# A change to a kernel

A Trainium2 kernel in raw Bass. Each change is traced through the code before it is run; then its result is given, and at the end why.

## The inputs

From the reference program:

~~~python
kernel_name = 'mk_decoder_preln_d1_seqx_r8_ec7f9f'
~~~

The reference program's inputs, by name, type and shape:

~~~text
x: float32 [32, 64, 256]
ctx_1024: float32 [32, 64, 128]
L0_attn_wq: float32 [256, 256]
L0_attn_wk: float32 [256, 256]
L0_attn_wv: float32 [256, 256]
L0_attn_wo: float32 [256, 256]
L0_attn_gq: float32 [256]
L0_attn_gk: float32 [256]
L0_attn_gv: float32 [256]
L0_attn_go: float32 [256]
L0_xattn_Wq: float32 [256, 2048]
L0_xattn_Wk: float32 [128, 2048]
L0_xattn_Wv: float32 [128, 2048]
L0_xattn_Wo: float32 [2048, 256]
L0_xattn_gq: float32 [128]
L0_xattn_gk: float32 [128]
L0_ffn_router_w: float32 [8, 256]
L0_ffn_gate_w: float32 [8, 688, 256]
L0_ffn_up_w: float32 [8, 688, 256]
L0_ffn_down_w: float32 [8, 256, 688]
~~~

## The kernel

This version passes the check below. Parts that the changes do not touch are left out, as marked.

~~~python
import concourse.bass as bass
from concourse import mybir
from contextlib import ExitStack
import math
F32 = mybir.dt.float32
F16 = mybir.dt.float16
BF16 = mybir.dt.bfloat16
I32 = mybir.dt.int32
U32 = mybir.dt.uint32
U16 = mybir.dt.uint16
ALU = mybir.AluOpType
ACT = mybir.ActivationFunctionType
AX = mybir.AxisListType
B, S, C = 32, 64, 256
P = 128
NT = B * S // P
NCH = C // P
# ... lines 18 to 20 left out
QKV = 3
MAGIC = 12582912.0
LN_EPS = 1e-5
IDENT, ONES, SAMEB, POS, PICK0, PICK1, BEFORE, CONSTS = 0, 128, 256, 384, 448, 576, 704, 832
# ... lines 25 to 27 left out
        self.engine, self.semaphore, self.count = engine, semaphore, 0
# ... lines 29 to 43 left out
W_UP = 64.0
NE, FF = 8, 688
FT = -(-FF // P)
FL = FF - (FT - 1) * P
GU, DH = NCH * FF, FT // 2 * C
CHUNK = GU + DH
def self_attention(nc, sem, dram, x_sb, cst, ao, arena):
    ctx = ExitStack()
    sb = lambda n, s, d: ctx.enter_context(nc.sbuf_tensor(n, s, d))
    pb = lambda n, s, d: ctx.enter_context(nc.psum_tensor(n, s, d))
    with ctx:
# ... lines 55 to 63 left out
        gains = sb("gains", [P, QKV, C], F32)
# ... lines 65 to 86 left out
        mx = [sb(f"mx{i}", [P, H1], F32) for i in range(2)]
        pT = [sb(f"pT{i}", [P, H1 // 2, P], F32) for i in range(2)]
        vb = [sb(f"vb{i}", [P, H1 // 2, 2, 2, D1], F32) for i in range(2)]
        den = [sb(f"den{i}", [P, H1], F32) for i in range(2)]
        rden = [sb(f"rden{i}", [P, H1], F32) for i in range(2)]
        banks = [pb(f"bank{i}", [P, 512], F32) for i in range(8)]
# ... lines 93 to 106 left out
        rows_done, mx_done, den_done = sem("rows_done"), sem("mx_done"), sem("den_done")
        s_done, s_read, sub_done, exp_done = sem("scores_done"), sem("scores_read"), sem("sub_done"), sem("exp_done")
        p_done, p_copied, v_done, v_copied = sem("p_transposed"), sem("pT_ready"), sem("v_done"), sem("v_ready")
        o_done, o_read = sem("o_done"), sem("o_read")
# ... lines 111 to 118 left out
        def tile_there(t, ahead=0):
            return not isinstance(t, int) or 0 <= t + ahead < NT
        with nc.Block() as block:
# ... lines 122 to 216 left out
                def attend(t, r):
                    if tile_there(t):
                        act.wait_ge(p_done, t + 1)
                        for k in range(2):
                            nc.scalar.copy(pT[r][:, k * 4:k * 4 + 4, :], banks[4 + k][:, :].rearrange("p (a b) -> p a b", a=4)).then_inc(p_copied, 1)
                    if tile_there(t, 3):
                        highs(t + 3, r ^ 1)
                    if tile_there(t):
                        values(t, r)
                    if tile_there(t, 1):
                        act.wait_ge(sub_done, t + 2)
                        nc.scalar.activation(sp[r ^ 1][:, :, :], sp[r ^ 1][:, :, :], ACT.Exp, scale=deq[:, 0, bass.ds(t + 1, 1)]).then_inc(exp_done, 1)
                    if tile_there(t, 2):
                        split(t + 2, r)
# ... lines 231 to 233 left out
            def _(dve):
# ... lines 235 to 310 left out
                def scores(t, r, first):
                    dve.wait_ge(s_done, t + 1)
                    if not first:
                        dve.wait_ge(p_done, t - 1)
                        dve.wait_ge(sub_done, t)
                    for k in range(2):
                        nc.vector.tensor_tensor(sp[r][:, k * 8:k * 8 + 8, :], banks[k][:, :].rearrange("p (h s) -> p h s", h=8),
                                                ak[:, bass.ds(t, 1), :].to_broadcast([P, 8, S]), ALU.mult).then_inc(s_read, 1)
                    dve.wait_ge(s_read, t * 2 + 2)
                    nc.vector.tensor_reduce(mx[r][:, :], sp[r][:, :, :], AX.X, ALU.max).then_inc(mx_done, 1)
                    dve.wait_ge(mx_done, t + 1)
                    nc.vector.tensor_tensor(sp[r][:, :, :], sp[r][:, :, :], mx[r][:, :].unsqueeze(2).to_broadcast([P, H1, S]), ALU.subtract).then_inc(sub_done, 1)
# ... lines 323 to 329 left out
                def outputs(t, r):
                    dve.wait_ge(o_done, t + 1)
                    dve.wait_ge(den_done, t * 2 + 2)
                    for b in range(2):
                        rows = slice(S * b, S * b + S)
# ... lines 335 to 337 left out
                def attend(t, r):
                    if tile_there(t, 2):
                        lows(t + 2, r)
                    if tile_there(t, 1):
                        scores(t + 1, r ^ 1, first=isinstance(t, int) and t < 1)
                    if tile_there(t):
                        sums(t, r, first=isinstance(t, int) and t < 2)
                    if tile_there(t, -1):
                        outputs(t - 1, r ^ 1)
                attention_rounds(dve, attend, -2, NT + 1)
            @block.tensor
            def _(pe):
# ... lines 350 to 382 left out
                def project(t):
                    for j in range(2):
                        for m in range(NM):
                            for k in range(NCH):
                                last = nc.tensor.matmul(banks[2 + j][:, m * P:(m + 1) * P], w_pad[:, j * NCH + k, m * HPR:(m + 1) * HPR].rearrange("p h a d -> p (h a d)"),
                                                        xT[:, j * NCH + k, bass.ds(t * P, P)], start=(k == 0), stop=(k == NCH - 1))
                    last.then_inc(qk_done, 1)
                def scores(t, r, first):
                    pe.wait_ge(qk_low, t * 2 + 2)
                    if not first:
                        pe.wait_ge(s_read, t * 2)
                    for j in range(HPR):
                        rows = slice(32 * j, 32 * j + 32)
                        if j >= 2:
                            pe.wait_ge(rows_done, t * 2 + j - 1)
                        for m in range(NM):
                            for b in range(2):
                                n = j // 2 * NM + m
                                for k_part in (k_high, k_low):
                                    last = nc.tensor.matmul(banks[j % 2][S * b:S * b + S, n * S:(n + 1) * S],
                                                            q_both[r][rows, m, b * S:b * S + S], k_part[r][rows, m, b * S:b * S + S],
                                                            start=(k_part is k_high), stop=(k_part is k_low))
                        if j < 2:
                            last.then_inc(rows_done, 1)
                    last.then_inc(s_done, 1)
# ... lines 408 to 427 left out
                def attend(t, r):
                    later = not isinstance(t, int) or t > 0
                    if tile_there(t):
                        if later:
                            pe.wait_ge(p_copied, t * 2)
                        probs(t, r)
                    if tile_there(t, 3):
                        if not isinstance(t, int) or t > -3:
                            pe.wait_ge(qk_low, t * 2 + 6)
                        project(t + 3)
                    if tile_there(t):
                        if later:
                            pe.wait_ge(v_copied, t * 4)
                        values(t)
                    if tile_there(t, 2):
                        scores(t + 2, r, first=isinstance(t, int) and t == -2)
                    if tile_there(t):
                        if later:
                            pe.wait_ge(o_read, t * 2)
                        outputs(t, r)
                attention_rounds(pe, attend, -3, NT)
H2, D2, CC = 16, 128, 128
NG, GT = 4, 4
GN = GT * P
H_UP, CTX_UP, P_UP = 4.0, 16.0, 1024.0
def attention_output(nc, sem, dram, x_sb, cst, ao, hT, wq, wk, wvo, cT, ck):
    ctx = ExitStack()
    sb = lambda n, s, d: ctx.enter_context(nc.sbuf_tensor(n, s, d))
    pb = lambda n, s, d: ctx.enter_context(nc.psum_tensor(n, s, d))
    with ctx:
# ... lines 458 to 464 left out
        identh = sb("identh_o", [P, P], F16)
# ... lines 466 to 483 left out
        banks = [pb(f"obank{i}", [P, 512], F32) for i in range(8)]
# ... lines 485 to 491 left out
        with nc.Block() as block:
# ... lines 493 to 515 left out
            def _(act):
# ... lines 517 to 551 left out
                with act.Fori(0, NT // 2) as i:
                    act.wait_ge(ht_done, i * 2 + 2)
                    nc.scalar.copy(hT[:, :, bass.ds(i * 2 * P + P, P)], banks[1][:, :].bitcast(F16)[:, 0:4 * P].rearrange("p (j n) -> p j n", n=P)).then_inc(hT_ready, 1)
            @block.vector
            def _(dve):
                c = Chain(dve, step)
                nc.vector.tensor_copy(ident16[:, :], cst[:, IDENT:IDENT + P]).then_inc(id_ready, 1)
                nc.vector.tensor_copy(identh[:, :], cst[:, IDENT:IDENT + P]).then_inc(id_ready, 1)
                def value_lows(first, end):
                    for n in range(first, end):
                        dve.wait_ge(vo_high, n + 1)
                        nc.vector.scalar_tensor_tensor(out=wvo[:, 1, 2 * n:2 * n + 2, :].rearrange("p h o -> p (h o)"), in0=banks[4 + n % 4][:, :], scalar=W_UP,
                                                       in1=wvo[:, 0, 2 * n:2 * n + 2, :].rearrange("p h o -> p (h o)"), op0=ALU.mult, op1=ALU.subtract).then_inc(vo_low, 1)
                token_stats(nc, c, ao, stats, mv)
                c.link(nc.vector.tensor_tensor(ms[:, :], mv[:, :, 0], mv[:, :, 0], ALU.mult))
                nc.vector.tensor_tensor(ms[:, :], ms[:, :], mv[:, :, 1], ALU.add).then_inc(stats_ready, 1)
                dve.wait_ge(in_w, 16)
                nc.vector.tensor_reduce(w_abs[:, :], wo_raw[:, :, :], AX.XY, ALU.add, apply_absolute_value=True).then_inc(wabs_ready, 1)
# ... lines 570 to 576 left out
                nc.vector.tensor_scalar(wo_raw[:, :, :], wo_raw[:, :, :], -1.0, MAGIC, ALU.max, ALU.add).then_inc(w_rounded, 1)
# ... lines 578 to 587 left out
                nc.vector.tensor_scalar(ao[:, :, :], ao[:, :, :], -128.0, MAGIC, ALU.max, ALU.add).then_inc(y_rounded, 1)
                with dve.Fori(0, NT // 4) as i:
                    for r in range(2):
                        dve.wait_ge(out_done, i * 2 + r + 1)
                        for a in range(2):
                            xs = x_sb[:, bass.ds(i * 4 + (2 * r + a), 1), :].rearrange("p a c -> p (a c)")
                            nc.vector.scalar_tensor_tensor(out=xs, in0=banks[2 + r][:, a * C:(a + 1) * C], scalar=deq[:, bass.ds(i * 4 + (2 * r + a), 1)],
                                                           in1=xs, op0=ALU.mult, op1=ALU.add).then_inc(x_ready, 1)
# ... lines 596 to 608 left out
                nc.vector.tensor_tensor(hp[:, :, 1, :], ao[:, :, :], hp[:, :, 0, :], ALU.subtract).then_inc(hl_ready, 1)
                value_lows(4, H2 // 2)
                with dve.Fori(0, NT // 2) as i:
                    dve.wait_ge(ht_done, i * 2 + 1)
                    nc.vector.tensor_copy(hT[:, :, bass.ds(i * 2 * P, P)], banks[0][:, :].bitcast(F16)[:, 0:4 * P].rearrange("p (j n) -> p j n", n=P)).then_inc(hT_even, 1)
            @block.tensor
            def _(pe):
                pe.wait_ge(wabs_ready, 1)
                nc.tensor.matmul(banks[2][:, 0:1], cst[:, ONES:ONES + P], w_abs[:, :], start=True, stop=True).then_inc(wsum_ready, 1)
# ... lines 618 to 629 left out
                def turn(u, r):
                    for a in range(2):
                        for k in range(NCH):
                            last = nc.tensor.transpose(banks[r][:, :].bitcast(BF16)[:, (a * NCH + k) * P:(a * NCH + k + 1) * P],
                                                       z[:, bass.ds(u * 2 + a, 1), k * P:(k + 1) * P].rearrange("p a c -> p (a c)"), ident16[:, :])
                    last.then_inc(zt_done, 1)
                def project(u, r, first=False):
                    pe.wait_ge(zT_ready, u + 1)
                    if not first:
                        pe.wait_ge(x_ready, (u - 1) * 2)
                    for a in range(2):
                        for k in range(NCH):
                            last = nc.tensor.matmul(banks[2 + r][:, a * C:(a + 1) * C], zT[:, r, a, k, :], wo_int[:, k, :], start=(k == 0), stop=(k == NCH - 1))
                    last.then_inc(out_done, 1)
                turn(0, 0)
                turn(1, 1)
                project(0, 0, first=True)
                turn(2, 0)
                project(1, 1, first=True)
                with pe.Fori(1, NT // 4 - 1) as i:
                    turn(i * 2 + 1, 1)
                    project(i * 2, 0)
                    turn(i * 2 + 2, 0)
                    project(i * 2 + 1, 1)
                turn(NT // 2 - 1, 1)
                project(NT // 2 - 2, 0)
                project(NT // 2 - 1, 1)
                value_weights(4, H2 // 2)
                pe.wait_ge(hl_ready, 1)
                pe.wait_ge(zT_ready, NT // 2)
                def turn_h(t, r):
                    for j in range(2):
                        for k in range(NCH):
                            n = j * NCH + k
                            last = nc.tensor.transpose(banks[r][:, :].bitcast(F16)[:, n * P:(n + 1) * P], hp[:, bass.ds(t, 1), j, k * P:(k + 1) * P].rearrange("p a c -> p (a c)"), identh[:, :])
                    last.then_inc(ht_done, 1)
                turn_h(0, 0)
                turn_h(1, 1)
                with pe.Fori(1, NT // 2) as i:
                    pe.wait_ge(hT_even, i)
                    turn_h(i * 2, 0)
# ... lines 671 to 716 stand in the diff
            def _(sp):
                sp.dma_start(gains[:, 0:1], dram["gq2"].rearrange("(p a) -> p a", a=1)).then_inc(g_in, 16)
# ... lines 719 to 929 stand in the diff
FH = FF // 2
HID_UP = 16.0
NCHUNK = 4
BIG = 1e30
TOK = CONSTS + 8 + NE + NSLOT
TILE = TOK + 1
COL = TILE + TOP * NT
PICKH = COL + P
def experts(nc, sem, dram, x_sb, cst, ao, arena, out):
    ctx = ExitStack()
    sb = lambda n, s, d: ctx.enter_context(nc.sbuf_tensor(n, s, d))
    pb = lambda n, s, d: ctx.enter_context(nc.psum_tensor(n, s, d))
    EIDX, SIDX = CONSTS + 8, CONSTS + 8 + NE
    TE = NT * NE
    with ctx:
        wgu = sb("wgu", [P, NE, GW], F16)
        wd = arena[:, :].bitcast(F16).rearrange("p (e n) -> p e n", e=NE)
        spare = arena[:, 3 * 2 * DH:]
        hp = spare[:, 0:NT * C].bitcast(F16).rearrange("p (t c) -> p t c", t=NT)
        small = spare[:, NT * C:]
        NJ = TOP * NT
        hits = small[:, 5 * TE:5 * TE + NJ * NSLOT // 2].bitcast(BF16).rearrange("p (a n) -> p a n", a=NJ)
        names_of = small[:, 5 * TE + NJ * NSLOT // 2:5 * TE + 3 * NJ * NSLOT // 2].bitcast(BF16).rearrange("p (a v n) -> p a v n", a=NJ, v=2)
        place_of = ao[:, 0:NT // 2, :].rearrange("p t c -> p (t c)").bitcast(BF16).rearrange("p (a q) -> p a q", a=NJ)
        shares_of = ao[:, NT // 2:, :].rearrange("p t c -> p (t c)").bitcast(BF16)[:, 0:NJ * 3 * NSLOT].rearrange("p (a v n) -> p a v n", a=NJ, v=3)
# ... lines 955 to 977 left out
        identh = sb("f_identh", [P, P], F16)
# ... lines 979 to 986 left out
        at = [sb(f"f_at{i}", [P, 1], U32) for i in range(2)]
# ... lines 988 to 1016 left out
        def slot_there(n, ahead=0):
# ... lines 1018 to 1020 left out
        with nc.Block() as block:
            @block.sync
            def _(sp):
# ... lines 1024 to 1037 left out
                for k in range(TOP * NCHUNK):
# ... lines 1039 to 1041 left out
                    first = 1 + j * NT * P + c * NT // NCHUNK * P
                    sp.dma_start(got[k % 4], dram["token_out"][first:first + NT // NCHUNK * P, :].rearrange("(t p) c -> p t c", p=P)).then_inc(got_in[k % 4], 16)
# ... lines 1044 to 1112 left out
            def _(dve):
# ... lines 1114 to 1180 left out
                for k in range(4):
                    part = slice(k * NJ // 4, (k + 1) * NJ // 4)
# ... lines 1183 to 1220 left out
                for k in range(TOP * NCHUNK):
                    xs = x_sb[:, k // TOP * NT // NCHUNK:(k // TOP + 1) * NT // NCHUNK, :]
# ... lines 1223 to 1227 left out
            def _(pe):
# ... lines 1229 to 1266 left out
                def gate_up(r, n):
# ... lines 1268 to 1272 left out
                    for g, bank in ((0, psg), (1, psu)):
                        for c in range(2):
                            terms = [(k, a, b) for k in range(NCH) for a, b in ((0, 0), (0, 1), (1, 0))]
                            for j, (k, a, b) in enumerate(terms):
                                at = ((g * 2 + a) * NCH + k) * FF + c * FH
# ... lines 1278 to 1280 left out
                def down(r, n):
# ... lines 1282 to 1286 left out
                    for f in range(FT):
                        rows = P if f < FT - 1 else FL
                        for a, b in ((0, 0), (0, 1), (1, 0)):
                            at = ((f // 3 * 2 + b) * 3 + f % 3) * C
# ... lines 1291 to 1327 left out
def decoder(nc, dram, out):
    ctx = ExitStack()
    with ctx:
        sem = lambda n: ctx.enter_context(nc.semaphore(n))
        sb = lambda n, s, d: ctx.enter_context(nc.sbuf_tensor(n, s, d))
        x_sb = sb("x_sb", [P, NT, C], F32)
        cst = sb("cst", [P, PICKH + 64], F32)
        ao = sb("ao", [P, NT, C], F32)
# ... lines 1336 to 1341 left out
        half = NT * C
        hT = arena[:, 0:half].bitcast(F16).rearrange("p (j n) -> p j n", j=2 * NCH)
        wq = arena[:, half:2 * half].bitcast(F16).rearrange("p (l k n) -> p l k n", l=2, k=NCH)
        wvo = arena[:, 2 * half:].bitcast(F16).rearrange("p (l h n) -> p l h n", l=2, h=H2)
        with nc.sbuf_tensor("wk", [P, 2, H2 * D2], F16) as wk, nc.sbuf_tensor("cT", [P, 2, NT * P], F16) as cT, nc.sbuf_tensor("ck", [P, 2, NT // 2, 2, 2 * CC], F16) as ck:
# ... lines 1347 to 1384 left out
~~~

## The check

Each version is built for the chip and then run in the instruction-level simulator with its race detector on. The run must end, and the outputs must be finite and agree with the reference within bounds. A version can fail by a data race, a semaphore race, a deadlock, NaN or inf, wrong values, a read of memory that it has not written, or a refusal by the build. The simulator fills memory that was never written with NaN and refuses most reads of bytes that still belong to an earlier tile.

## Change 1, to the kernel above

~~~diff
--- before.py
+++ after.py
@@ -671,46 +671,46 @@
                     pe.wait_ge(hT_ready, i)
                     turn_h(i * 2 + 1, 1)
 SCORE_SCALE = D2 ** 0.5 / (H_UP * W_UP * W_UP)
-NPART = 4
+NU = H2 // 2
 RW = GT * S
 def cross_attention(nc, sem, over, dram, x_sb, cst, ao, hT, wq, wk, wvo, cT, ck):
     ctx = ExitStack()
     sb = lambda n, s, d: ctx.enter_context(nc.sbuf_tensor(n, s, d))
     pb = lambda n, s, d: ctx.enter_context(nc.psum_tensor(n, s, d))
     with ctx:
-        q_hl = sb("q_hl", [P, 2, H2, GN], F16)
-        k_hl = sb("k_hl", [P, 2, H2, GN], F16)
-        rec_k = ao[:, :, :].rearrange("p h (t s) -> p h t s", t=GT)
+        q32 = sb("q32", [P, H2, GN], F32)
+        k32 = sb("k32", [P, H2, GN], F32)
+        rec_k = ao[:, :, :]
         rec_q = sb("rec_q", [P, GT, 32], F32)
-        log_q = sb("log_q", [P, P], F32)
-        lq_done, lq_turned = sem("x_lq_done"), sem("x_lq_turned")
-        gains = sb("x_gains", [P, 5], F32)
-        log_done = sem("x_log_done")
-        sqq = [sb(f"sqq{i}", [P, GN], F32) for i in range(2)]
-        sqk = [sb(f"sqk{i}", [P, GN], F32) for i in range(2)]
-        sc = [sb(f"x_sc{i}", [P, GT, S], F32) for i in range(2)]
-        pf = [sb(f"x_pf{i}", [P, GT, S], F32) for i in range(2)]
-        mx = [sb(f"x_mx{i}", [P, GT], F32) for i in range(2)]
-        den = [sb(f"x_den{i}", [P, GT], F32) for i in range(2)]
-        rden = [sb(f"x_rden{i}", [P, GT], F32) for i in range(2)]
-        p_hl = [sb(f"x_p{i}", [P, 2, GT * S], F16) for i in range(2)]
-        pT = [sb(f"x_pT{i}", [P, 2, 2, P], F16) for i in range(2)]
+        turn_q = sb("turn_q", [P, P], F32)
+        eps = sb("x_eps", [P, 1], F32)
+        gains = sb("x_gains", [P, 3], F32)
+        work = sb("x_work", [P, 4, GN], F32)
+        sqq, sqk = [work[:, i] for i in (0, 1)], [work[:, i] for i in (2, 3)]
+        sc = [work[:, i].rearrange("p (a s) -> p a s", s=S) for i in (0, 1)]
+        pf = [work[:, i].rearrange("p (a s) -> p a s", s=S) for i in (2, 3)]
+        mx = [sb(f"x_mx{i}", [P, 2 * GT], F32) for i in range(2)]
+        den = [sb(f"x_den{i}", [P, 2 * GT], F32) for i in range(2)]
+        rden = [sb(f"x_rden{i}", [P, 2 * GT], F32) for i in range(2)]
+        p_hl = [sb(f"x_p{i}", [P, 2, GN], F16) for i in range(2)]
+        pT = sb("x_pT", [P, 2, 2, 2, P], F16)
         o_hl = [sb(f"x_o{i}", [P, 2, GN], F16) for i in range(2)]
         identh = sb("x_identh", [P, P], F16)
         ck_now = sb("ck_now", [P, 2, 2, 2, 2 * CC], F16)
-        ck_ready = sem("x_ck_ready")
-        banks = [pb(f"xbank{i}", [P, 512], F32) for i in range(8)]
-        mx_done = sem("x_mx_done")
-        g_in, g_ready = sem("x_gains_in"), sem("x_gain_ready")
-        q_done, k_done, sq_done, high_done, ql_done, kl_done, ss_done = (sem("x_" + n) for n in ("q_done", "k_done", "sq_done", "high_done", "ql_done", "kl_done", "ss_done"))
-        s_done, s_read, sub_done, exp_done, den_done, pf_done, ph_done, pl_done = (sem("x_" + n) for n in ("s_done", "s_read", "sub_done", "exp_done", "den_done", "pf_done", "ph_done", "pl_done"))
-        t_done, pT_done, o_done, oh_done, ol_done, acc_done, x_done, rec_done = (sem("x_" + n) for n in ("t_done", "pT_done", "o_done", "oh_done", "ol_done", "acc_done", "x_done", "rec_done"))
-        def rounds(engine, h_first, h_last, body, g):
-            with engine.Fori(h_first // 2, (h_last + 1) // 2) as i:
-                for r in range(2):
-                    body(i * 2 + r, r, g * H2 + i * 2 + r)
-        def there(h, ahead):
-            return not isinstance(h, int) or 0 <= h + ahead < H2
+        qb = [pb(f"xbank_q{i}", [P, 512], F32) for i in range(2)]
+        ob = pb("xbank_o", [P, 4, 512], F32)
+        acc = [pb(f"xbank_a{i}", [P, 512], F32) for i in range(2)]
+        g_in, g_ready, ck_ready = sem("x_gains_in"), sem("x_gain_ready"), sem("x_ck_ready")
+        q_done, k_done, sq_done, ss_done = (sem("x_" + n) for n in ("q_done", "k_done", "sq_done", "ss_done"))
+        q_kept, k_kept, root_done, rk_done = (sem("x_" + n) for n in ("q_kept", "k_kept", "root_done", "rk_done"))
+        lq_done, lq_turned, rq_done, rqk_done = (sem("x_" + n) for n in ("lq_done", "lq_turned", "rq_done", "rqk_done"))
+        s_done, s_read, mx_done, sub_done, exp_done, sum_done, den_done, rden_done = (sem("x_" + n) for n in ("s_done", "s_read", "mx_done", "sub_done", "exp_done", "sum_done", "den_done", "rden_done"))
+        pf_done, ph_done, pl_done, t_done, pT_done = (sem("x_" + n) for n in ("pf_done", "ph_done", "pl_done", "t_done", "pT_done"))
+        o_done, oh_done, ol_done, acc_done, x_done = (sem("x_" + n) for n in ("o_done", "oh_done", "ol_done", "acc_done", "x_done"))
+        def pair_there(u):
+            return 0 <= u < NU
+        def head_there(h):
+            return 0 <= h < H2
         nc.clear_and_free_semaphores(over)
         with nc.Block() as block:
             @block.sync
@@ -719,211 +719,235 @@
                 sp.dma_start(gains[:, 1:2], dram["gk2"].rearrange("(p a) -> p a", a=1)).then_inc(g_in, 16)
             @block.gpsimd
             def _(pool):
-                def probabilities(h, r, n):
-                    if there(h, 1):
-                        pool.wait_ge(ph_done, n + 2)
-                        nc.gpsimd.tensor_tensor(p_hl[r ^ 1][:, 1, :], pf[r ^ 1][:, :, :].rearrange("p t s -> p (t s)"), p_hl[r ^ 1][:, 0, :], ALU.subtract).then_inc(pl_done, 1)
+                def both_norms(u, g):
+                    rk = rec_k[:, 2 * u:2 * u + 2, :].rearrange("p h (t s) -> p h t s", s=S)
+                    rq = rec_q[:, :, 2 * u:2 * u + 2].rearrange("p t h -> p h t").unsqueeze(3).to_broadcast([P, 2, GT, S])
+                    nc.gpsimd.tensor_tensor(rk, rk, rq, ALU.mult).then_inc(rqk_done, 1)
+                def softmax(u, g):
+                    if pair_there(u + 1):
+                        n = g * NU + u + 1
+                        r = (u + 1) % 2
+                        pool.wait_ge(rden_done, n + 1)
+                        if u >= 1:
+                            pool.wait_ge(ph_done, n - 1)
+                        nc.gpsimd.tensor_tensor(pf[r], sc[r], rden[r][:, :].unsqueeze(2).to_broadcast([P, 2 * GT, S]), ALU.mult).then_inc(pf_done, 1)
+                    if pair_there(u + 3) and u >= -1:
+                        both_norms(u + 3, g)
+                    if pair_there(u + 1):
+                        pool.wait_ge(ph_done, n + 1)
+                        pool.wait_ge(pf_done, n + 1)
+                        nc.gpsimd.tensor_tensor(p_hl[r][:, 1, :], pf[r].rearrange("p a s -> p (a s)"), p_hl[r][:, 0, :], ALU.subtract).then_inc(pl_done, 1)
                 with pool.Fori(0, NG) as g:
                     pool.wait_ge(x_done, g * 2 + 1)
                     for l in range(2):
                         nc.gpsimd.tensor_copy(ck_now[:, l], ck[:, l, bass.ds(g * 2, 2)]).then_inc(ck_ready, 1)
-                    probabilities(-1, 1, g * H2 - 1)
-                    rounds(pool, 0, H2 - 3, probabilities, g)
-                    for h in (H2 - 2, H2 - 1):
-                        probabilities(h, h % 2, g * H2 + h)
+                    pool.wait_ge(rq_done, g + 1)
+                    pool.wait_ge(rk_done, g * H2 + H2)
+                    both_norms(0, g)
+                    both_norms(1, g)
+                    for u in range(-1, NU):
+                        softmax(u, g)
             @block.scalar
             def _(act):
-                def heads(h, r, n):
-                    act.wait_ge(q_done, n + 1)
-                    nc.scalar.activation(sqq[r][:, :], banks[r][:, :], ACT.Square, scale=1.0 / (H_UP * W_UP)).then_inc(sq_done, 1)
-                    nc.scalar.copy(q_hl[:, 0, bass.ds(h, 1), :].rearrange("p a n -> p (a n)"), banks[r][:, :]).then_inc(high_done, 1)
-                    act.wait_ge(k_done, n + 1)
-                    nc.scalar.activation(sqk[r][:, :], banks[2 + r][:, :], ACT.Square, scale=1.0 / (CTX_UP * W_UP)).then_inc(sq_done, 1)
-                    nc.scalar.activation(k_hl[:, 0, bass.ds(h, 1), :].rearrange("p a n -> p (a n)"), banks[2 + r][:, :], ACT.Copy, scale=gains[:, 2:3]).then_inc(high_done, 1)
-                def logs(h, r, n):
-                    act.wait_ge(ss_done, n + 1)
-                    nc.scalar.activation(rec_k[:, bass.ds(h, 1)].rearrange("p a t s -> p (a t s)"), banks[4 + r][:, 0:RW], ACT.Ln, bias=gains[:, 3:4]).then_inc(log_done, 1)
-                def query_logs():
-                    nc.scalar.activation(log_q[:, :], banks[7][:, 0:P], ACT.Ln, bias=gains[:, 3:4]).then_inc(lq_done, 1)
-                def query_norms(g):
-                    act.wait_ge(lq_turned, g + 1)
-                    nc.scalar.activation(rec_q[:, :, :].rearrange("p t h -> p (t h)"), banks[7][:, P:2 * P], ACT.Exp, scale=-0.5, bias=gains[:, 4:5]).then_inc(rec_done, 1)
-                def key_norms(g, part):
-                    if part == 0:
-                        act.wait_ge(log_done, g * H2 + H2)
-                    rk = rec_k[:, part * H2 // NPART:(part + 1) * H2 // NPART]
-                    nc.scalar.activation(rk, rk, ACT.Exp, scale=-0.5).then_inc(rec_done, 1)
-                def softmax(h, r, n):
-                    if there(h, -1):
-                        act.wait_ge(t_done, n)
-                        nc.scalar.copy(pT[r ^ 1][:, :, :, :].rearrange("p l a n -> p (l a n)"), banks[2 + (r ^ 1)][:, :].bitcast(F16)[:, 0:4 * P]).then_inc(pT_done, 1)
-                    if there(h, -2):
-                        act.wait_ge(o_done, n - 1)
-                        nc.scalar.mul(o_hl[r][:, 0, :], banks[4 + r][:, :], 1.0 / P_UP).then_inc(oh_done, 1)
-                    if there(h, 2):
-                        act.wait_ge(sub_done, n + 3)
-                        for t in range(GT):
-                            nc.scalar.activation(sc[r][:, t, :], sc[r][:, t, :], ACT.Exp, scale=rec_q[:, t, bass.ds(h + 2, 1)],
-                                                 accum_out=den[r][:, t:t + 1]).then_inc(exp_done, 1)
-                    if there(h, 1):
-                        act.wait_ge(pf_done, n + 2)
-                        nc.scalar.copy(p_hl[r ^ 1][:, 0, :], pf[r ^ 1][:, :, :].rearrange("p t s -> p (t s)")).then_inc(ph_done, 1)
-                def heads_and_logs(h, r, n):
-                    heads(h, r, n)
-                    logs(h - 1, r ^ 1, n - 1)
-                act.wait_ge(g_ready, 4)
+                def heads(h, g):
+                    n, r = g * H2 + h, h % 2
+                    act.wait_ge(q_kept, n + 1)
+                    if h >= 2:
+                        act.wait_ge(ss_done, n - 1)
+                    nc.scalar.activation(sqq[r], q32[:, h, :], ACT.Square, scale=1.0 / (H_UP * W_UP)).then_inc(sq_done, 1)
+                    act.wait_ge(k_kept, n + 1)
+                    nc.scalar.activation(sqk[r], ob[:, r, :], ACT.Square, scale=1.0 / (CTX_UP * W_UP)).then_inc(sq_done, 1)
+                def key_root(h, g):
+                    act.wait_ge(ss_done, g * H2 + h + 1)
+                    nc.scalar.activation(rec_k[:, h, :], ob[:, 2 + h % 2, 0:RW], ACT.Sqrt, bias=eps[:, :]).then_inc(root_done, 1)
+                def out_high(h, g):
+                    act.wait_ge(o_done, g * H2 + h + 1)
+                    nc.scalar.mul(o_hl[h % 2][:, 0, :].rearrange("p (b n) -> p b n", b=2), ob[:, h % 2 * 2:h % 2 * 2 + 2, 0:RW], 1.0 / P_UP).then_inc(oh_done, 1)
+                def softmax(u, g):
+                    if head_there(2 * u - 1):
+                        out_high(2 * u - 1, g)
+                    if pair_there(u + 1):
+                        n, r = g * NU + u + 1, (u + 1) % 2
+                        act.wait_ge(pf_done, n + 1)
+                        if u >= 1:
+                            act.wait_ge(t_done, n - 1)
+                        nc.scalar.copy(p_hl[r][:, 0, :], pf[r].rearrange("p a s -> p (a s)")).then_inc(ph_done, 1)
+                    if pair_there(u):
+                        act.wait_ge(t_done, g * NU + u + 1)
+                        nc.scalar.copy(pT[:, :, :, :, :].rearrange("p e l a n -> p (e l a n)"), qb[1][:, :].bitcast(F16)).then_inc(pT_done, 1)
+                    if pair_there(u + 2):
+                        act.wait_ge(sub_done, g * NU + u + 3)
+                        nc.scalar.activation(sc[u % 2], sc[u % 2], ACT.Exp).then_inc(exp_done, 1)
+                    if pair_there(u):
+                        out_high(2 * u, g)
+                act.wait_ge(g_ready, 3)
                 with act.Fori(0, NG) as g:
-                    heads(0, 0, g * H2)
-                    heads_and_logs(1, 1, g * H2 + 1)
-                    rounds(act, 2, H2 - 1, heads_and_logs, g)
-                    logs(H2 - 1, 1, g * H2 + H2 - 1)
-                    query_logs()
-                    for h in (-2, -1, 0, 1):
-                        key_norms(g, h + 2)
-                        if h == -2:
-                            query_norms(g)
-                            act.wait_ge(rec_done, g * (1 + NPART) + 2)
-                        softmax(h, h % 2, g * H2 + h)
-                    rounds(act, 2, H2 - 3, softmax, g)
-                    for h in range(H2 - 2, H2 + 2):
-                        softmax(h, h % 2, g * H2 + h)
+                    for h in range(H2):
+                        heads(h, g)
+                        if h:
+                            key_root(h - 1, g)
+                    key_root(H2 - 1, g)
+                    nc.scalar.activation(turn_q[:, :], acc[1][:, 0:P], ACT.Sqrt, bias=eps[:, :]).then_inc(root_done, 1)
+                    for u in range(-2, NU + 1):
+                        softmax(u, g)
             @block.vector
             def _(dve):
                 dve.wait_ge(g_in, 32)
                 nc.vector.scalar_tensor_tensor(out=gains[:, 2:3], in0=gains[:, 0:1], scalar=1.0 / CTX_UP, in1=gains[:, 1:2], op0=ALU.mult, op1=ALU.mult).then_inc(g_ready, 1)
                 nc.vector.tensor_copy(identh[:, :], cst[:, IDENT:IDENT + P]).then_inc(g_ready, 1)
-                nc.vector.memset(gains[:, 3:4], D2 * LN_EPS).then_inc(g_ready, 1)
-                nc.vector.memset(gains[:, 4:5], math.log(SCORE_SCALE)).then_inc(g_ready, 1)
-                dve.wait_ge(g_ready, 4)
-                def heads(h, r, n):
-                    dve.wait_ge(high_done, n * 2 + 1)
-                    nc.vector.tensor_tensor(q_hl[:, 1, bass.ds(h, 1), :].rearrange("p a n -> p (a n)"), banks[r][:, :],
-                                            q_hl[:, 0, bass.ds(h, 1), :].rearrange("p a n -> p (a n)"), ALU.subtract).then_inc(ql_done, 1)
-                    dve.wait_ge(high_done, n * 2 + 2)
-                    nc.vector.scalar_tensor_tensor(out=k_hl[:, 1, bass.ds(h, 1), :].rearrange("p a n -> p (a n)"), in0=banks[2 + r][:, :], scalar=gains[:, 2:3],
-                                                   in1=k_hl[:, 0, bass.ds(h, 1), :].rearrange("p a n -> p (a n)"), op0=ALU.mult, op1=ALU.subtract).then_inc(kl_done, 1)
-                def softmax(h, r, n):
-                    if there(h, 2):
-                        dve.wait_ge(s_done, n + 3)
-                        if not isinstance(h, int) or h >= 0:
-                            dve.wait_ge(pf_done, n + 1)
-                        for b in range(2):
-                            rows = slice(b * S, b * S + S)
-                            nc.vector.tensor_tensor(sc[r][rows, :, :], banks[r][rows, :].rearrange("p (t b s) -> p t b s", t=GT, b=2)[:, :, b, :],
-                                                    rec_k[rows, bass.ds(h + 2, 1)].rearrange("p a t s -> p (a t) s"), ALU.mult).then_inc(s_read, 1)
-                        dve.wait_ge(s_read, n * 2 + 6)
-                        nc.vector.tensor_reduce(mx[r][:, :], sc[r][:, :, :], AX.X, ALU.max).then_inc(mx_done, 1)
-                        dve.wait_ge(mx_done, n + 3)
-                        nc.vector.tensor_tensor(sc[r][:, :, :], sc[r][:, :, :], mx[r][:, :].unsqueeze(2).to_broadcast([P, GT, S]), ALU.subtract).then_inc(sub_done, 1)
-                    if there(h, 1):
-                        dve.wait_ge(exp_done, n * GT + 2 * GT)
-                        nc.vector.reciprocal(rden[r ^ 1][:, :], den[r ^ 1][:, :]).then_inc(den_done, 1)
-                        dve.wait_ge(den_done, n + 2)
-                        if not isinstance(h, int) or h >= 1:
-                            dve.wait_ge(pl_done, n)
-                        nc.vector.scalar_tensor_tensor(out=pf[r ^ 1][:, :, :], in0=sc[r ^ 1][:, :, :], scalar=P_UP, in1=rden[r ^ 1][:, :].unsqueeze(2).to_broadcast([P, GT, S]),
-                                                       op0=ALU.mult, op1=ALU.mult).then_inc(pf_done, 1)
-                    if there(h, -2):
-                        dve.wait_ge(oh_done, n - 1)
-                        nc.vector.scalar_tensor_tensor(out=o_hl[r][:, 1, :], in0=banks[4 + r][:, :], scalar=1.0 / P_UP, in1=o_hl[r][:, 0, :],
-                                                       op0=ALU.mult, op1=ALU.subtract).then_inc(ol_done, 1)
+                nc.vector.memset(eps[:, :], D2 * LN_EPS).then_inc(g_ready, 1)
+                dve.wait_ge(g_ready, 3)
+                def key_norm(h, g):
+                    dve.wait_ge(root_done, g * (H2 + 1) + h + 1)
+                    nc.vector.reciprocal(rec_k[:, h, :], rec_k[:, h, :]).then_inc(rk_done, 1)
+                def heads(h, g):
+                    n, r = g * H2 + h, h % 2
+                    dve.wait_ge(q_done, n + 1)
+                    nc.vector.tensor_copy(q32[:, h, :], qb[r][:, :]).then_inc(q_kept, 1)
+                    dve.wait_ge(k_done, n + 1)
+                    nc.vector.tensor_scalar(k32[:, h, :], ob[:, r, :], gains[:, 2:3], None, ALU.mult).then_inc(k_kept, 1)
+                def query_norms(g):
+                    key_norm(H2 - 1, g)
+                    dve.wait_ge(root_done, g * (H2 + 1) + H2 + 1)
+                    nc.vector.reciprocal(turn_q[:, :], turn_q[:, :]).then_inc(lq_done, 1)
+                    dve.wait_ge(lq_turned, g + 1)
+                    nc.vector.tensor_scalar(rec_q[:, :, :].rearrange("p t h -> p (t h)"), acc[1][:, P:2 * P], SCORE_SCALE, None, ALU.mult).then_inc(rq_done, 1)
+                def out_low(h, g):
+                    dve.wait_ge(oh_done, g * H2 + h + 1)
+                    nc.vector.scalar_tensor_tensor(out=o_hl[h % 2][:, 1, :].rearrange("p (b n) -> p b n", b=2), in0=ob[:, h % 2 * 2:h % 2 * 2 + 2, 0:RW], scalar=1.0 / P_UP,
+                                                   in1=o_hl[h % 2][:, 0, :].rearrange("p (b n) -> p b n", b=2), op0=ALU.mult, op1=ALU.subtract).then_inc(ol_done, 1)
+                def softmax(u, g):
+                    if head_there(2 * u - 1):
+                        out_low(2 * u - 1, g)
+                    if pair_there(u + 2):
+                        n, r = g * NU + u + 2, u % 2
+                        dve.wait_ge(s_done, n + 1)
+                        dve.wait_ge(rqk_done, n + 1)
+                        if u >= 0:
+                            dve.wait_ge(pf_done, n - 1)
+                        nc.vector.tensor_tensor(sc[r].rearrange("p a s -> p (a s)"), qb[0][:, :], rec_k[:, 2 * u + 4:2 * u + 6, :].rearrange("p h c -> p (h c)"), ALU.mult).then_inc(s_read, 1)
+                        dve.wait_ge(s_read, n + 1)
+                        nc.vector.tensor_reduce(mx[r][:, :], sc[r], AX.X, ALU.max).then_inc(mx_done, 1)
+                        dve.wait_ge(mx_done, n + 1)
+                        nc.vector.tensor_tensor(sc[r], sc[r], mx[r][:, :].unsqueeze(2).to_broadcast([P, 2 * GT, S]), ALU.subtract).then_inc(sub_done, 1)
+                        dve.wait_ge(exp_done, n + 1)
+                        nc.vector.tensor_reduce(den[r][:, :], sc[r], AX.X, ALU.add).then_inc(sum_done, 1)
+                        dve.wait_ge(sum_done, n + 1)
+                        nc.vector.reciprocal(den[r][:, :], den[r][:, :]).then_inc(den_done, 1)
+                        dve.wait_ge(den_done, n + 1)
+                        nc.vector.tensor_scalar(rden[r][:, :], den[r][:, :], P_UP, None, ALU.mult).then_inc(rden_done, 1)
+                    if pair_there(u):
+                        out_low(2 * u, g)
                 dve.sem_inc(x_done, 1)
                 with dve.Fori(0, NG) as g:
-                    rounds(dve, 0, H2 - 1, heads, g)
-                    dve.wait_ge(rec_done, g * (1 + NPART) + 1)
-                    for h in (-2, -1, 0, 1):
-                        softmax(h, h % 2, g * H2 + h)
-                    rounds(dve, 2, H2 - 3, softmax, g)
-                    for h in range(H2 - 2, H2 + 2):
-                        softmax(h, h % 2, g * H2 + h)
+                    for h in range(H2):
+                        heads(h, g)
+                        if h:
+                            key_norm(h - 1, g)
+                    query_norms(g)
+                    for u in range(-2, NU + 1):
+                        softmax(u, g)
                     dve.wait_ge(acc_done, g + 1)
                     for a in range(2):
                         xs = x_sb[:, bass.ds(g * GT + 2 * a, 2), :].rearrange("p a c -> p (a c)")
-                        nc.vector.scalar_tensor_tensor(out=xs, in0=banks[6 + a][:, :], scalar=1.0 / (CTX_UP * W_UP), in1=xs, op0=ALU.mult, op1=ALU.add).then_inc(x_done, 1)
+                        nc.vector.scalar_tensor_tensor(out=xs, in0=acc[a][:, :], scalar=1.0 / (CTX_UP * W_UP), in1=xs, op0=ALU.mult, op1=ALU.add).then_inc(x_done, 1)
             @block.tensor
             def _(pe):
-                def heads(g):
-                    def project(h, r, n, first=False):
-                        if not first:
-                            pe.wait_ge(ql_done, n - 1)
-                            pe.wait_ge(kl_done, n - 1)
-                        terms = [(k, a, b) for k in range(NCH) for a, b in ((0, 0), (0, 1), (1, 0))]
-                        for j, (k, a, b) in enumerate(terms):
-                            last = nc.tensor.matmul(banks[r][:, :], wq[:, a, k, h * D2:(h + 1) * D2], hT[:, b * NCH + k, bass.ds(g * GN, GN)], start=(j == 0), stop=(j == len(terms) - 1))
-                        last.then_inc(q_done, 1)
+                def project(h, g):
+                    n, r = g * H2 + h, h % 2
+                    if h >= 2:
+                        pe.wait_ge(q_kept, n - 1)
+                        pe.wait_ge(k_kept, n - 1)
+                    terms = [(k, a, b) for k in range(NCH) for a, b in ((0, 0), (0, 1), (1, 0))]
+                    for j, (k, a, b) in enumerate(terms):
+                        last = nc.tensor.matmul(qb[r][:, :], wq[:, a, k, h * D2:(h + 1) * D2], hT[:, b * NCH + k, bass.ds(g * GN, GN)], start=(j == 0), stop=(j == len(terms) - 1))
+                    last.then_inc(q_done, 1)
+                    for j, (a, b) in enumerate(((0, 0), (0, 1), (1, 0))):
+                        last = nc.tensor.matmul(ob[:, r, :], wk[:, a, h * D2:(h + 1) * D2], cT[:, b, bass.ds(g * GN, GN)], start=(j == 0), stop=(j == 2))
+                    last.then_inc(k_done, 1)
+                def squares(h, g):
+                    n, r = g * H2 + h, h % 2
+                    pe.wait_ge(sq_done, n * 2 + 2)
+                    if h == 0:
+                        pe.wait_ge(x_done, g * 2 + 1)
+                    if h >= 2:
+                        pe.wait_ge(root_done, g * (H2 + 1) + h - 1)
+                    for t in range(GT):
+                        nc.tensor.matmul(acc[1][32 * t:32 * t + 32, 0:P], cst[:, PICKH + 31 - h:PICKH + 63 - h], sqq[r][:, t * P:(t + 1) * P], start=(h == 0), stop=(h == H2 - 1))
+                    for b in range(2):
+                        last = nc.tensor.matmul(ob[b * S:b * S + S, 2 + r, 0:RW], cst[:, ONES:ONES + S],
+                                                sqk[r].rearrange("p (t b s) -> p t b s", b=2, s=S)[:, :, b, :], start=True, stop=True)
+                    last.then_inc(ss_done, 1)
+                def turn_norms(g):
+                    pe.wait_ge(lq_done, g + 1)
+                    nc.tensor.transpose(acc[1][:, P:2 * P], turn_q[:, :], cst[:, IDENT:IDENT + P]).then_inc(lq_turned, 1)
+                def scores(u, g):
+                    if u:
+                        pe.wait_ge(s_read, g * NU + u)
+                    else:
+                        pe.wait_ge(q_kept, g * H2 + H2)
+                        pe.wait_ge(k_kept, g * H2 + H2)
+                    for e in range(2):
+                        for t in range(GT):
+                            for b in range(2):
+                                at = slice(t * P + b * S, t * P + b * S + S)
+                                last = nc.tensor.matmul(qb[0][b * S:b * S + S, e * RW + t * S:e * RW + t * S + S], q32[:, 2 * u + e, at], k32[:, 2 * u + e, at], start=True, stop=True)
+                    last.then_inc(s_done, 1)
+                def turn_p(u, g):
+                    pe.wait_ge(pl_done, g * NU + u + 1)
+                    for e in range(2):
+                        for l in range(2):
+                            for a in range(2):
+                                n = (e * 2 + l) * 2 + a
+                                last = nc.tensor.transpose(qb[1][:, :].bitcast(F16)[:, n * P:(n + 1) * P], p_hl[u % 2][:, l, e * RW + a * P:e * RW + (a + 1) * P], identh[:, :])
+                    last.then_inc(t_done, 1)
+                def attend(h, g):
+                    pe.wait_ge(pT_done, g * NU + h // 2 + 1)
+                    if h == 0:
+                        pe.wait_ge(ck_ready, g * 2 + 2)
+                        pe.wait_ge(rk_done, g * H2 + H2)
+                    for a in range(2):
+                        for b in range(2):
+                            for j, (l, m) in enumerate(((0, 0), (0, 1), (1, 0))):
+                                for half in range(2):
+                                    rows = slice(half * S, half * S + S)
+                                    at = (2 * a + b) * S
+                                    last = nc.tensor.matmul(ob[:, h % 2 * 2 + half, at:at + S], ck_now[rows, l, a, half, b * CC:(b + 1) * CC],
+                                                            pT[rows, h % 2, m, a, b * S:b * S + S], start=(j == 0), stop=(j == 2))
+                    last.then_inc(o_done, 1)
+                def project_out(h, g):
+                    pe.wait_ge(ol_done, g * H2 + h + 1)
+                    if h == 0:
+                        pe.wait_ge(rq_done, g + 1)
+                    for t in range(GT):
+                        at = (t % 2 * 2 + t // 2) * P
                         for j, (a, b) in enumerate(((0, 0), (0, 1), (1, 0))):
-                            last = nc.tensor.matmul(banks[2 + r][:, :], wk[:, a, h * D2:(h + 1) * D2], cT[:, b, bass.ds(g * GN, GN)], start=(j == 0), stop=(j == 2))
-                        last.then_inc(k_done, 1)
-                    def squares(h, r, n, first=False):
-                        pe.wait_ge(sq_done, n * 2 + 2)
-                        if h == 0:
-                            pe.wait_ge(x_done, g * 2 + 1)
-                        if not first:
-                            pe.wait_ge(log_done, n - 1)
-                        for t in range(GT):
-                            nc.tensor.matmul(banks[7][32 * t:32 * t + 32, 0:P], cst[:, PICKH + 31 - h:PICKH + 63 - h], sqq[r][:, t * P:(t + 1) * P], start=(h == 0), stop=(h == H2 - 1))
-                        for b in range(2):
-                            last = nc.tensor.matmul(banks[4 + r][b * S:b * S + S, 0:RW], cst[:, ONES:ONES + S],
-                                                    sqk[r][:, :].rearrange("p (t b s) -> p t b s", b=2, s=S)[:, :, b, :], start=True, stop=True)
-                        last.then_inc(ss_done, 1)
+                            last = nc.tensor.matmul(acc[t // 2][:, (t % 2) * C:(t % 2 + 1) * C], o_hl[h % 2][:, a, at:at + P], wvo[:, b, h, :],
+                                                    start=(h == 0 and j == 0 and t % 2 == 0), stop=(h == H2 - 1 and j == 2), skip_group_check=True)
+                    if h == H2 - 1:
+                        last.then_inc(acc_done, 1)
+                def softmax(u, g):
+                    if pair_there(u + 2):
+                        scores(u + 2, g)
+                    if pair_there(u):
+                        turn_p(u, g)
+                    for e in range(2):
+                        if head_there(2 * u - 2 + e):
+                            project_out(2 * u - 2 + e, g)
+                        if pair_there(u):
+                            attend(2 * u + e, g)
+                pe.wait_ge(g_ready, 3)
+                with pe.Fori(0, NG) as g:
                     for h in range(H2 + 1):
                         if h < H2:
-                            project(h, h % 2, g * H2 + h, first=h < 2)
+                            project(h, g)
                         if h:
-                            squares(h - 1, (h - 1) % 2, g * H2 + h - 1, first=h < 3)
-                def turn_norms(g):
-                    pe.wait_ge(lq_done, g + 1)
-                    nc.tensor.transpose(banks[7][:, P:2 * P], log_q[:, :], cst[:, IDENT:IDENT + P]).then_inc(lq_turned, 1)
-                def softmax(h, r, n):
-                    if there(h, -1):
-                        pe.wait_ge(pl_done, n)
-                        for l in range(2):
-                            for a in range(2):
-                                last = nc.tensor.transpose(banks[2 + (r ^ 1)][:, :].bitcast(F16)[:, (l * 2 + a) * P:(l * 2 + a + 1) * P], p_hl[r ^ 1][:, l, a * P:(a + 1) * P], identh[:, :])
-                        last.then_inc(t_done, 1)
-                    if there(h, 2):
-                        if not isinstance(h, int) or h >= 0:
-                            pe.wait_ge(s_read, n * 2 + 2)
-                        else:
-                            pe.wait_ge(log_done, n - h + H2)
-                            pe.wait_ge(ql_done, n - h + H2)
-                            pe.wait_ge(kl_done, n - h + H2)
-                        for t in range(GT):
-                            for j, (a, b) in enumerate(((0, 0), (0, 1), (1, 0))):
-                                last = nc.tensor.matmul(banks[r][:, t * P:(t + 1) * P], q_hl[:, a, bass.ds(h + 2, 1), t * P:(t + 1) * P].rearrange("p a n -> p (a n)"),
-                                                        k_hl[:, b, bass.ds(h + 2, 1), t * P:(t + 1) * P].rearrange("p a n -> p (a n)"), start=(j == 0), stop=(j == 2))
-                        last.then_inc(s_done, 1)
-                    if there(h, -3):
-                        start = h == 3 if isinstance(h, int) else False
-                        pe.wait_ge(ol_done, n - 2)
-                        for t in range(GT):
-                            for j, (a, b) in enumerate(((0, 0), (0, 1), (1, 0))):
-                                last = nc.tensor.matmul(banks[6 + t // 2][:, (t % 2) * C:(t % 2 + 1) * C], o_hl[r ^ 1][:, a, t * P:(t + 1) * P],
-                                                        wvo[:, b, bass.ds(h - 3, 1), :].rearrange("p a n -> p (a n)"),
-                                                        start=(start and j == 0 and t % 2 == 0), stop=(isinstance(h, int) and h == H2 + 2 and j == 2), skip_group_check=True)
-                    if isinstance(h, int) and h == H2 + 2:
-                        last.then_inc(acc_done, 1)
-                    if there(h, -1):
-                        pe.wait_ge(pT_done, n)
-                        for a in range(2):
-                            for p2 in range(2):
-                                for b in range(2):
-                                    cols = slice((a * 2 + p2) * P + b * S, (a * 2 + p2) * P + b * S + S)
-                                    for j, (l, m) in enumerate(((0, 0), (0, 1), (1, 0))):
-                                        last = nc.tensor.matmul(banks[4 + (r ^ 1)][:, cols], ck_now[:, l, a, p2, b * CC:(b + 1) * CC],
-                                                                pT[r ^ 1][:, m, a, b * S:b * S + S], start=(j == 0), stop=(j == 2))
-                        last.then_inc(o_done, 1)
-                pe.wait_ge(g_ready, 4)
-                with pe.Fori(0, NG) as g:
-                    heads(g)
-                    pe.wait_ge(ck_ready, g * 2 + 2)
-                    for h in (-2, -1, 0, 1, 2):
-                        softmax(h, h % 2, g * H2 + h)
-                        if h == -2:
-                            turn_norms(g)
-                    pe.wait_ge(rec_done, g * (1 + NPART) + 2)
-                    for h in range(3, H2 + 3):
-                        softmax(h, h % 2, g * H2 + h)
+                            squares(h - 1, g)
+                    scores(0, g)
+                    turn_norms(g)
+                    scores(1, g)
+                    for u in range(NU + 1):
+                        softmax(u, g)
 TOP = 2
 NSLOT = (TOP * NT * P + NE * (P - 1)) // P
 GW = 2 * 2 * GU
~~~

### Trace

1. Hunks in order.
 - Constants: `NPART` goes, `NU = H2 // 2` = 8 arrives; RW = 256, GN = 512.
 - Buffers: `q32`/`k32` in fp32 replace the f16 high/low pairs. `work` [P,4,512] holds `sqq`, `sqk`, later `sc`, `pf`. `pT` becomes single. PSUM becomes `qb` (2 banks), `ob` (4), `acc` (2).
 - Semaphores renamed and regrouped.
 - GpSimd: takes `rec_k *= rec_q` and the `pf` product.
 - Scalar: Sqrt instead of Ln/Exp norms, one Exp per pair.
 - Vector: reciprocals, sums, `q32`/`k32` copies.
 - Tensor: fp32 scores, half-row `attend`, permuted `project_out`; all loops but g unrolled.

2. Space. `q32`, `k32` take 32768 B each, as `q_hl`, `k_hl` did. Squares, `sc`, `pf` fall from 12288 to 8192 B; `p_hl` grows by 2048 B. The total shrinks. PSUM is 2+4+2 = 8 banks, and every matmul output stays inside one 2 KiB bank.

3. Heads, PE against readers. `project(h)` waits `q_kept, n - 1` and `k_kept, n - 1`, which are Vector reads only. Does it overwrite `ob[:, r, :]` while Scalar still squares it? PE issues `project(2)` after `squares(0)`, which waits `sq_done, n * 2 + 2`; in general `project(h)` follows `squares(h-2)`. The PE wait covers the Scalar read.

4. Square buffers and key sums. Scalar waits `ss_done, n - 1` before rewriting `sqq[r]`, which means squares(h-2) finished (h=2, g=0: value 1). `squares(h)` waits `root_done, g * (H2 + 1) + h - 1`, which is key_root(h-2); 17 increments per group match 16 roots plus `turn_q`. Vector's `key_norm(h)` waits the (h+1)th. Trip order: PE project 0, project 1, squares 0; Scalar heads 0, heads 1, root 0; Vector heads 0, heads 1, norm 0. No engine needs a later step of another.

5. Norm values. `turn_q` is sqrt(sum + D2·eps) over all 128 rows (four quadrants of 32, the unused rows zero sums), so the reciprocal is finite. It is transposed into `acc[1][:, P:2 * P]` and multiplied by SCORE_SCALE: equal to the removed exp(-0.5·ln + ln SCORE_SCALE). `rec_k[p, h, t*64+s]` times `rec_q[p, t, h]` broadcast over s gives the full factor, so Exp without scale is right. `scores` uses k scaled by `gains[:, 2:3]` as before. fp32 operands are already used with `sqq`.

6. `work` reuse. `sc[0]` is `sqq[0]`: Vector's first write waits `s_done`, whose matmul follows all squares on PE; matmuls complete in program order, as the Trainium skill's TensorE page states. `pf` is written after `rden_done`, later still. Next group: Scalar's first `sqq` write waits `q_kept`, and Vector reaches that copy only past `acc_done`, which needs head 15, hence every `pl_done`.

7. Group boundary. `project(0)`, `project(1)` carry no wait for h < 2. `qb[0]`: pair 7's read precedes `rden_done`, `pf_done`, `ph_done`, `pl_done`, awaited by turn_p(7). `qb[1]`: attend(14) waits `pT_done, g*8+8`. `ob` banks 0–3: project_out(14) and (15) wait `ol_done`, which follows `oh_done`. `acc` is guarded by `x_done, g * 2 + 1` in squares(0). Ordered throughout.

8. Softmax pair loop. Vector pair u+2 writes `sc[r]` after `pf_done, n - 1` (u=0: pair 0), and that also frees `rden[r]`. `rqk_done` counts: pairs 0 and 1, then u+3 for u = -1..4, eight per group; Vector's n+1 matches. Pool's chain rq_done ← lq_turned ← turn_norms stands before `scores(1)`, and that one waits pair 0's `s_read`, so no cycle there.

9. Middle trip u=3. PE: scores(5) needs s_read of pair 4, given in Vector trip 2. turn_p(3) needs pl of pair 3, from pool trip 2. project_out(4) needs out_low(4), the end of Vector trip 2, whose pair 4 needs scores(4) from PE trip 2, already issued. attend(6) needs pT of pair 3; Scalar's trip 3 first needs attend(5), in PE trip 2, and `pf_done` of pair 4. project_out(5) needs out_low(5), the start of Vector trip 3. No cycle. Last trip u=8: out_high(15), out_low(15), project_out(14), (15), `acc_done`.

10. Pool reuse of `pf[r]`. Writing pair u+1 waits `ph_done, n - 1` for Scalar's read of pair u-1. Pool's own subtract of pair u-1 also read it. Is that exposed? It is an earlier instruction than Pool's product of pair u, and `pool.wait_ge(pf_done, n + 1)` for pair u waits for that product, so the subtract's read is complete before the later write. The cross-core staleness warning concerns partitions of another core. The RAW pair has `pool.wait_ge(pf_done, n + 1)`.

11. Single `pT`. Scalar overwrites for pair u after `t_done, g*NU+u+1`; turn_p(u) comes after attend(2u-1) on PE. `p_hl[r]`: Scalar waits `t_done, n - 1`, pool's low half follows `ph_done`. `qb[1]` is rewritten by turn_p(u) after the previous `pT_done`. Eight f16 transposes fill 1024 elements, one bank exactly, all copied.

12. `attend`. It contracts 64 rows per half, two row tiles. Could both write one bank? half selects `h % 2 * 2 + half`, so banks differ. Interleaved accumulation groups also sit in different banks, and each (a,b) group ends before the next start clears that bank's bits. Is dropping the other 64 rows right? The old sum ran over 128 rows with `p2` selected in `ck_now`; since its result for tile 2a+p2 had to be free of the other tile, those rows must be zero there. The filling lines are left out. Bank reuse: attend(0) follows k_kept and sq_done; attend(1) into banks 2, 3 follows `rk_done`.

13. Output order. Column half*256 + (2a+b)*64 makes tile t = 2a+half start at (t%2*2 + t//2)*128: `at = (t % 2 * 2 + t // 2) * P`. `o_hl[h%2]` is rewritten after o_done(h), and attend(h) follows project_out(h-2). `acc[1]` restarts only after `rq_done`; t=3's first matmul finds cleared bits.

14. Operand rules. Vector takes one PSUM input per instruction; GpSimd touches SBUF only; `tensor_scalar` with None for scalar2 is plain. AP ranks are at most three free dimensions.

15. Weighing. No fault was found. Riskiest is single-buffered `pT` and the shared `work`; `act.wait_ge(t_done, g * NU + u + 1)` closes the former and `dve.wait_ge(s_done, n + 1)` the latter. The pool WAR on `pf` remains a small doubt. The forecast is a pass.

Verdict before the run: it passes the check (chance of passing: 82 in 100).

### Result

The version passed the check. It also gave the right result on a Trainium2 chip.

## Why change 1 passed

A near version failed with a data race:

~~~text
PsumBankConflict: PSUM bank conflict (core 0): Activation READ(xbank0) and the earlier DVE READ(xbank0) both use PSUM bank 0, partitions 0-31, and nothing orders them: the earlier instruction is DVE instruction #465 and engine Activation is only synchronized with DVE instructions through #464.
Prior Instruction I-3179 : DVE TensorCopy wait:S[x_q_done]>=R[DVE_tmp_3176] out=[dt.float32@q32_set:[[8192, 128], [1, 512]]] in=[dt.float32@xbank0_set:[[512, 128], [1, 512]]]  update:S[x_q_kept]++1
[cut]
~~~

From that version to this one (the hunks that bear on the fault; 8 others are left out):

~~~diff
--- before.py
+++ after.py
@@ -752,16 +752,16 @@
                 def heads(h, g):
                     n, r = g * H2 + h, h % 2
-                    act.wait_ge(q_done, n + 1)
+                    act.wait_ge(q_kept, n + 1)
                     if h >= 2:
                         act.wait_ge(ss_done, n - 1)
-                    nc.scalar.activation(sqq[r], banks[r][:, :], ACT.Square, scale=1.0 / (H_UP * W_UP)).then_inc(sq_done, 1)
-                    act.wait_ge(k_done, n + 1)
-                    nc.scalar.activation(sqk[r], banks[2 + r][:, :], ACT.Square, scale=1.0 / (CTX_UP * W_UP)).then_inc(sq_done, 1)
+                    nc.scalar.activation(sqq[r], q32[:, h, :], ACT.Square, scale=1.0 / (H_UP * W_UP)).then_inc(sq_done, 1)
+                    act.wait_ge(k_kept, n + 1)
+                    nc.scalar.activation(sqk[r], ob[:, r, :], ACT.Square, scale=1.0 / (CTX_UP * W_UP)).then_inc(sq_done, 1)
                 def key_root(h, g):
                     act.wait_ge(ss_done, g * H2 + h + 1)
-                    nc.scalar.activation(rec_k[:, h, :], ob[:, h % 2, 0:RW], ACT.Sqrt, bias=eps[:, :]).then_inc(root_done, 1)
+                    nc.scalar.activation(rec_k[:, h, :], ob[:, 2 + h % 2, 0:RW], ACT.Sqrt, bias=eps[:, :]).then_inc(root_done, 1)
                 def out_high(h, g):
                     act.wait_ge(o_done, g * H2 + h + 1)
-                    nc.scalar.mul(o_hl[h % 2][:, 0, :].rearrange("p (b n) -> p b n", b=2), ob[:, :, h % 2 * RW:(h % 2 + 1) * RW], 1.0 / P_UP).then_inc(oh_done, 1)
+                    nc.scalar.mul(o_hl[h % 2][:, 0, :].rearrange("p (b n) -> p b n", b=2), ob[:, h % 2 * 2:h % 2 * 2 + 2, 0:RW], 1.0 / P_UP).then_inc(oh_done, 1)
                 def softmax(u, g):
                     if head_there(2 * u - 1):
@@ -805,7 +804,7 @@
                     n, r = g * H2 + h, h % 2
                     dve.wait_ge(q_done, n + 1)
-                    nc.vector.tensor_copy(q32[:, h, :], banks[r][:, :]).then_inc(q_kept, 1)
+                    nc.vector.tensor_copy(q32[:, h, :], qb[r][:, :]).then_inc(q_kept, 1)
                     dve.wait_ge(k_done, n + 1)
-                    nc.vector.tensor_scalar(k32[:, h, :], banks[2 + r][:, :], gains[:, 2:3], None, ALU.mult).then_inc(k_kept, 1)
+                    nc.vector.tensor_scalar(k32[:, h, :], ob[:, r, :], gains[:, 2:3], None, ALU.mult).then_inc(k_kept, 1)
                 def query_norms(g):
                     key_norm(H2 - 1, g)
@@ -816,5 +815,5 @@
                 def out_low(h, g):
                     dve.wait_ge(oh_done, g * H2 + h + 1)
-                    nc.vector.scalar_tensor_tensor(out=o_hl[h % 2][:, 1, :].rearrange("p (b n) -> p b n", b=2), in0=ob[:, :, h % 2 * RW:(h % 2 + 1) * RW], scalar=1.0 / P_UP,
+                    nc.vector.scalar_tensor_tensor(out=o_hl[h % 2][:, 1, :].rearrange("p (b n) -> p b n", b=2), in0=ob[:, h % 2 * 2:h % 2 * 2 + 2, 0:RW], scalar=1.0 / P_UP,
                                                    in1=o_hl[h % 2][:, 0, :].rearrange("p (b n) -> p b n", b=2), op0=ALU.mult, op1=ALU.subtract).then_inc(ol_done, 1)
                 def softmax(u, g):
@@ -911,7 +912,7 @@
                                 for half in range(2):
                                     rows = slice(half * S, half * S + S)
-                                    at = h % 2 * RW + (2 * a + b) * S
-                                    last = nc.tensor.matmul(ob[:, half, at:at + S], ck_now[rows, l, a, half, b * CC:(b + 1) * CC],
-                                                            pT[h % 2][rows, m, a, b * S:b * S + S], start=(j == 0), stop=(j == 2))
+                                    at = (2 * a + b) * S
+                                    last = nc.tensor.matmul(ob[:, h % 2 * 2 + half, at:at + S], ck_now[rows, l, a, half, b * CC:(b + 1) * CC],
+                                                            pT[rows, h % 2, m, a, b * S:b * S + S], start=(j == 0), stop=(j == 2))
                     last.then_inc(o_done, 1)
                 def project_out(h, g):
~~~

The easiest break is the pair of Vector and Scalar readers behind each projection. The near version let Scalar square `banks[r]` after `act.wait_ge(q_done, n + 1)`, while Vector's `q32` copy read the same bank after the same PE signal. The message names exactly that: an Activation read and a DVE read of `xbank0`, bank 0, partitions 0-31, with nothing between them. The rule is in the message, and the Trainium skill's PSUM page agrees: two engines may not touch one bank and quadrant together, reads against reads included.

Here `act.wait_ge(q_kept, n + 1)` precedes a Square that reads `q32[:, h, :]` in SBUF, so Scalar does not read `qb[r]` in `heads`. The key side still has two readers of `ob[:, r, :]`, and `act.wait_ge(k_kept, n + 1)` puts Scalar's after Vector's. The near version's `k_done` wait left the same gap (likely next; not run).

The output banks are closed too. `ob[:, h % 2 * 2:h % 2 * 2 + 2, 0:RW]` gives the two head parities separate banks, `dve.wait_ge(oh_done, g * H2 + h + 1)` orders the two readers of one head, and PE reaches attend(h) after `ol_done` of head h-2.

The trace in hindsight. The forecast was right. The deciding pair was only half examined: step 3 quotes the PE waits and closes PE against the readers, but never asks whether Scalar and Vector may read `ob[:, r, :]` together; `act.wait_ge(k_kept, n + 1)` closes that. Step 15 named `pT` and `work` as riskiest, not this bank sharing. Steps 4 and 8 recount correctly: 16 + 1 `root_done`, 2 + 6 `rqk_done` per group.

Step 12's zero rows in `ck_now` were inferred, since the filling lines are left out; the right result on the chip supports that inference. Step 15's doubt about `pf` closes by `pool.wait_ge(pf_done, n + 1)` for pair u: it waits for a Pool product issued after the subtract of pair u-1, and it stands before the write of pair u+1.

To carry over. When a change makes Vector and Scalar both read a matmul result, check that one waits for the other's completion, or reads an SBUF copy, since a shared wait on PE leaves two reads of one PSUM bank unordered.
